# A change to a kernel

A Trainium2 kernel in raw Bass. Each change is traced through the code before it is run; then its result is given, and at the end why.

## The inputs

From the reference program:

~~~python
kernel_name = 'mk_conv_attn_hybrid_d2_conv_nhwc768_r4_42ea50'
~~~

The reference program's inputs, by name, type and shape:

~~~text
x: float32 [8, 16, 16, 192]
L0_conv_n1_w: float32 [192]
L0_conv_n1_b: float32 [192]
L0_conv_qkv_w: float32 [192, 576]
L0_conv_qkv_b: float32 [576]
L0_conv_proj_w: float32 [192, 192]
L0_conv_proj_b: float32 [192]
L0_conv_rel_pos_h: float32 [27, 16]
L0_conv_rel_pos_w: float32 [27, 16]
L0_conv_n2_w: float32 [192]
L0_conv_n2_b: float32 [192]
L0_conv_lin1_w: float32 [192, 768]
L0_conv_lin1_b: float32 [768]
L0_conv_lin2_w: float32 [768, 192]
L0_conv_lin2_b: float32 [192]
L1_attn_W_qkv: float32 [192, 576]
L1_attn_b_qkv: float32 [576]
L1_attn_W_out: float32 [192, 192]
L1_attn_b_out: float32 [192]
L1_ffn_phi: float32 [4, 256, 192]
L1_ffn_w1: float32 [4, 192, 768]
L1_ffn_b1: float32 [4, 768]
L1_ffn_w2: float32 [4, 768, 192]
L1_ffn_b2: float32 [4, 192]
~~~

## The kernel

This version passes the check below. Parts that the changes do not touch are left out, as marked.

~~~python
from contextlib import ExitStack
import concourse.bass as bass
from concourse import mybir
P = 128
F32 = mybir.dt.float32
F32R = mybir.dt.float32r
BF16 = mybir.dt.bfloat16
ALU = mybir.AluOpType
ACT = mybir.ActivationFunctionType
AX = mybir.AxisListType
B, H, W, D = 8, 16, 16, 192
T = H * W
TT = T // P
PAIRS = B // 2
NT = 2 * TT
N = NT * P
R1 = D - P
MLP = 4 * D
MC = MLP // P
WS, NH, HD = 14, 12, 16
G, HG = 3, 4
HP = NH // 2
HALF = WS // 2
QT = HALF * WS
QR = HALF * W
EW = W - WS
EREAL = 2 * H * EW
EPAD = WS * WS - EW * EW
EKEYS = EREAL + EPAD
UH = 2
MAIN = 2 * NH // UH
UNITS = MAIN + NH // UH
OUTS = UNITS // 2
V_BANKS = 7, 6, 5
REL_BANKS = (2, 4, 5, 1), (7, 3, 6, 0)
AH, AD = 3, 64
NE, NS = 4, 256
ST = NE * NS // P
CQ, CK, CV = 0, G * P, 2 * G * P
CL1 = CV + D
CA = CL1 + MLP
CAV = CA + 3 * P
CPHI = CA + 3 * D
CW1 = CPHI + NE * NS
WALL = CW1 + NE * MLP
CHUNK = 256
N1, CQB, CKB, N2, L1B = (2 * G + n for n in (0, 4, 6, 8, 12))
E1B = L1B + MC
NCHUNK = WALL // CHUNK
QKV_CHUNKS = -(-CL1 // CHUNK)
QKV = QKV_CHUNKS * CHUNK
A_CHUNKS = CW1 // CHUNK
L2ROW = 96
VB = 7 * HD
EPS = 1e-5
NEG = -1.0e30
def build(nc, x, xe, wall0, wall1, rel, wp, w2a, w2e, bias_cols, bias_rows, b2r, c_ident, c_keys,
          c_border, c_mask, out):
    with ExitStack() as ctx:
        def sb(name, shape, dt=F32):
            return ctx.enter_context(nc.sbuf_tensor(name, shape, dt))
        def sem(name):
            return ctx.enter_context(nc.semaphore(name))
        xres = sb("xres", [P, B * TT, D])
        ws = sb("ws", [P, 4, CW1], F32R)
        with nc.sbuf_tensor("room", [P, 4 * (WALL - CW1)], F32) as room:
            pass
        wx = sb("wx", [P, 4, WALL - CW1], F32R)
        xs = sb("xs", [P, 3, N + P + 4 * QT], F32R)
        ident = sb("ident", [P, P])
        wproj = sb("wproj", [P, 2, 2, D])
        bcol = sb("bcol", [P, 48])
        brow = sb("brow", [P, 2, D])
        stage = sb("stage", [P, 2, CHUNK])
        st6 = sb("st6", [P, NT + 1, 6])
# ... lines 76 to 78 left out
        xn = sb("xn", [P, NT + 1, 256])
        xt = sb("xt", [P, 2, N + P])
        nm = sb("nm", [P, 2, HG])
        rs = sb("rs", [P, 2, HG])
        cnm = nm.rearrange("p a b -> p (a b)").rearrange("p (a b) -> p a b", b=2)
        AREA = 16640
        area = sb("area", [P, AREA])
        ps = ctx.enter_context(nc.psum_tensor("ps", [P, 8, 512], F32))
        def views(spec):
            got, at = [], 0
            for shape in spec:
                size = 1
                for n in shape:
                    size *= n
                v = area[:, at:at + size]
                if len(shape) == 2:
                    v = v.rearrange("p (a b) -> p a b", b=shape[1])
                elif len(shape) == 3:
                    v = v.rearrange("p (a b c) -> p a b c", b=shape[1], c=shape[2])
                elif len(shape) == 4:
                    v = v.rearrange("p (a b c d) -> p a b c d", b=shape[1], c=shape[2], d=shape[3])
                got.append(v)
                at += size
            assert at <= AREA, at
            return got
# ... lines 104 to 116 left out
        (hT, w2l) = views([(MC, N), (MC, D)])
        CAT = MC * N + MC * D
        (_, cqk, cq2, cv, _, cp, cpt, co) = views([
            (CAT,), (2, 2, N), (2, 2, N), (2 * NT, AH, AD + 1), (376,), (2, 3 * P), (2, 3 * P), (NT, D)])
        CU = 2 * AH
        CUNITS = PAIRS * CU
        (dd, dt_, _, ct, bc, w2x, b2row) = views([
            (2, 2, NE * NS), (4, 2, T), (ST * 2,), (ST, N), (N,), (NE * MC, D), (NE, D)])
        yy = area[:, 0:2 * ST * (D + 1)].rearrange("p (b s d) -> p b s d", b=2, d=D + 1)
        hTd = area[:, 2 * ST * (D + 1):2 * ST * (D + 1) + MC * N].rearrange("p (a b) -> p a b", b=N)
        slots = [ws[:, k, 0:NE * 2 * NS] for k in range(3)]
        dstat = sb("dstat", [P, 5, 2 * ST])
        ncm, csum, rcs = (dstat[:, k, :] for k in range(3))
        pm = dstat[:, 3:5, :].rearrange("p a b -> p (a b)").rearrange("p (n s) -> p n s", s=ST)
        nrm, rrs = sb("nrm", [P, NT]), sb("rrs", [P, NT])
        identb = sb("identb", [P, P], BF16)
        maskb = sb("maskb", [P, P], BF16)
        ot0, ot1 = area[:, AREA - 2 * N:AREA - N], area[:, AREA - N:AREA]
        ld_x, ld_w, ld_c, ld_l2, ld_w2, ld_p, ld_e, ld_q, ld_r = (
            sem(n) for n in ("ld_x", "ld_w", "ld_c", "ld_l2", "ld_w2", "ld_p", "ld_e", "ld_q", "ld_r"))
# ... lines 137 to 140 left out
        ln_mv, ln_rstd, ln_xn, ln_tr, ln_tr_e, ln_xt, ln_xt_e, ln_hi, ln_split = (
            sem(n) for n in ("ln_mv", "ln_rstd", "ln_xn", "ln_tr", "ln_tr_e", "ln_xt", "ln_xt_e", "ln_hi", "ln_split"))
# ... lines 143 to 156 left out
        d_l, d_ra, d_rv, d_rt, d_pm, d_nm, d_bt, d_bc, d_cs, d_ce = (
            sem(n) for n in ("d_l", "d_ra", "d_rv", "d_rt", "d_pm", "d_nm", "d_bt", "d_bc", "d_cs", "d_ce"))
        d_ncm, d_dt, d_rc, d_own, d_dn, d_dtr, d_de, d_da = (
            sem(n) for n in ("d_ncm", "d_dt", "d_rc", "d_own", "d_dn", "d_dtr", "d_de", "d_da"))
        d_st, d_sh, d_ss, d_h, d_gelu, d_y, d_ye, d_o, d_res, stored = (
            sem(n) for n in ("d_st", "d_sh", "d_ss", "d_h", "d_gelu", "d_y", "d_ye", "d_o", "d_res", "stored"))
        mm = nc.tensor.matmul
        def product(out_, wcols, xcols, weights_moving=False):
            x0, x1, x2 = xcols
            c0, c1 = wcols
            w_ = ws[:, :, c0:c1] if c0 < CW1 else wx[:, :, c0 - CW1:c1 - CW1]
            pairs = [(w_[:, 0], x0), (w_[:, 1], x0), (w_[:, 0], x1), (w_[:, 2], x2), (w_[:, 3], x2)]
            for n, (wp_, xp_) in enumerate(pairs):
                l, r = (xp_, wp_) if weights_moving else (wp_, xp_)
                last = mm(out_, l, r, start=n == 0, stop=n == len(pairs) - 1)
            return last
        def xcols(a, b):
            return [xs[:, k, a:b] for k in range(3)]
        def scols(a, b):
            return [s[:, a:b] for s in slots]
        def loop(eng, body):
            with eng.Fori(0, PAIRS - 1) as it:
                body(it, True)
            body(PAIRS - 1, False)
        def unit(u):
            if u < MAIN:
                return QR, 2, 2 * QT, u // HP, u % HP
            return P, 1, EKEYS, None, u - MAIN
        def operands(a):
            return a % 2 * G + a // 2
        from_one = dict(pe=(a_v, a_s, b_y, d_st, d_o, d_y, o_proj), dve=(o_res, b_res, a_on, d_res, d_ye, d_ss),
                        act=(b_gelu, d_gelu, a_pta))
        def start_counts(eng, name):
            for s_ in from_one[name]:
                eng.sem_inc(s_, 1)
        def slot_cols(t, b, h):
            return t.rearrange("p (e b s) -> p e b s", e=NE, b=2)[:, 2 * h:2 * h + 2, b, :]
        gate = [sem(f"gate_{n}") for n in ("pe", "dve", "pool")]
        def gated(eng, n):
            eng.sem_inc(gate[n], 1)
        def position_terms(copy, cols, q):
            got = ps[:, REL_BANKS[cols][q], 0:384].rearrange("p (k a x) -> p a k x", k=4, a=2 * G)
            for r in range(HG):
                rows = slice(64 * (r % 2) + 32 * cols, 64 * (r % 2) + 32 * cols + 32)
                to = qs[rows, r // 2 * 2 * G:(r // 2 + 1) * 2 * G].rearrange("p a (y x) -> p a y x", x=W)
                to = to.rearrange("p a y x -> p a x y") if cols else to
                last = copy(to[:, :, 4 * q:4 * q + 4, :], got[32 * r:32 * r + 32])
            return last
        block = ctx.enter_context(nc.Block())
        @block.sync
        def _(sp):
            sp.dma_start(xres[:, 0:NT, :], x[0:N].rearrange("(t p) d -> p t d", p=P)).then_inc(ld_x, 16)
            sp.dma_start(xedge, xe[0]).then_inc(ld_x, 16)
            for k, wall in enumerate((wall0, wall1)):
                sp.dma_start(first[:, k], wall[:, 0:QKV]).then_inc(ld_q, 16)
            for dst, src in ((ident[:], c_ident), (bcol[:], bias_cols), (brow[:], bias_rows), (kc, c_keys),
                             (kec, c_border), (pt[:, 0, 0, 0:P], c_mask)):
                sp.dma_start(dst, src).then_inc(ld_c, 16)
            sp.wait_ge(setup_pool, 3)
            for r in range(HG):
                q = slice(32 * r, 32 * r + 32)
                sp.dma_start(relt[q, :, q], rel[q]).then_inc(ld_p, 16)
            sp.dma_start(xres[:, NT:, :], x[N:].rearrange("(t p) d -> p t d", p=P)).then_inc(ld_r, 16)
            sp.dma_start(wproj[:], wp).then_inc(ld_r, 16)
            for n in range(1, PAIRS):
                sp.wait_ge(ln_xn, n)
                sp.dma_start(xedge, xe[n]).then_inc(ld_e, 16)
            sp.wait_ge(o_res, 1 + 2 * PAIRS)
            sp.dma_start(w2l, w2a).then_inc(ld_l2, 16)
            sp.wait_ge(o_res, 1 + 4 * PAIRS)
            sp.dma_start(w2x, w2e).then_inc(ld_w2, 16)
            sp.dma_start(b2row, b2r).then_inc(ld_w2, 16)
            for it in range(PAIRS):
                sp.wait_ge(d_res, 1 + NT * (it + 1))
                sp.dma_start(out[it * N:(it + 1) * N].rearrange("(t p) d -> p t d", p=P),
                             xres[:, it * NT:(it + 1) * NT, :]).then_inc(stored, 16)
            sp.wait_ge(stored, 16 * PAIRS)
        @block.gpsimd
        def _(pool):
            nc.gpsimd.memset(mhalf[:], -0.5).then_inc(setup_pool, 1)
            pool.wait_ge(setup_pool, 1)
            nc.gpsimd.memset(ot1[R1:P, :], 1.0).then_inc(setup_pool, 1)
            pool.wait_ge(setup_pool, 2)
            nc.gpsimd.memset(relt.rearrange("p a b -> p (a b)"), 0.0).then_inc(setup_pool, 1)
            pool.wait_ge(setup_pool, 3)
            def norm_scale(f, tiles, k):
                pool.wait_ge(ln_mv, f + 1)
                gated(pool, 2)
                nc.gpsimd.tensor_scalar(rstd[:, 0:tiles], mv[:, 0:tiles, 1], EPS, 1.0, ALU.add, ALU.mult)\
                    .then_inc(pool_own, 1)
                pool.wait_ge(pool_own, k)
                nc.gpsimd.tensor_tensor(rstd[:, 0:tiles], rstd[:, 0:tiles], mhalf[:, 0:tiles], ALU.pow)\
                    .then_inc(ln_rstd, 1)
            def split_chunk(c, k, experts=False, final=False):
                pool.wait_ge(ld_w, (c - QKV_CHUNKS) * 32 + 32)
                gated(pool, 2)
                to, cols = ws, bass.ds(c * CHUNK, CHUNK)
                if experts:
                    to, cols = wx, bass.ds(c * CHUNK - CW1, CHUNK)
                nc.gpsimd.tensor_copy(to[:, 0, cols], stage[:, 0, :]).then_inc(pool_own, 1)
                nc.gpsimd.tensor_copy(to[:, 2, cols], stage[:, 1, :]).then_inc(pool_own, 1)
                pool.wait_ge(pool_own, k + 2)
                nc.gpsimd.tensor_tensor(to[:, 1, cols], stage[:, 0, :], to[:, 0, cols].bitcast(F32), ALU.subtract)\
                    .then_inc(pool_own, 1)
                nc.gpsimd.tensor_tensor(to[:, 3, cols], stage[:, 1, :], to[:, 2, cols].bitcast(F32), ALU.subtract)\
                    .then_inc(pool_own, 1)
                pool.wait_ge(pool_own, k + 4)
                pool.sem_inc(w_split, 1)
                if final:
                    return
                cols2 = bass.ds((c + 1) * CHUNK, CHUNK)
                pool.dma_start(stage[:, 0, :], wall0[:, cols2]).then_inc(ld_w, 16)
                pool.dma_start(stage[:, 1, :], wall1[:, cols2]).then_inc(ld_w, 16)
# ... lines 270 to 275 left out
            assert per * (PAIRS - 1) == rest
            def body(it, nxt, chunks):
                n = 4 * per + 1
                base = it * n + k0
# ... lines 280 to 292 left out
                nc.gpsimd.tensor_copy(kef[:, :, 0:WS * EW].rearrange("p a (y x) -> p a y x", x=EW),
                                      kf[:, :, 0:WS * W].rearrange("p a (y x) -> p a y x", x=W)[:, :, :, WS:W])\
                                          .then_inc(a_kae, 1)
                nc.gpsimd.tensor_copy(kef[:, :, EREAL // 2:EREAL], kf[:, :, WS * W:T]).then_inc(a_kae, 1)
                pool.wait_ge(a_qa, it * 4 + 4)
                pool.wait_ge(a_qw, it * 4 + 4)
                gated(pool, 2)
                nc.gpsimd.tensor_copy(qb[:, :, 0:EREAL // 2].rearrange("p a (y x) -> p a y x", x=EW),
                                      qs.rearrange("p a (y x) -> p a y x", x=W)[:, :, :, WS:W]).then_inc(a_qb, 1)
                nc.gpsimd.tensor_copy(qb[:, :, EREAL // 2:EREAL], qs[:, :, WS * W:T]).then_inc(a_qb, 1)
                if nxt:
                    norm_scale(it + 1, NT + 1, base + 1)
# ... lines 305 to 311 left out
            def dispatch_combine(n):
                for s in range(ST):
                    pool.wait_ge(d_rc, n * ST + s + 1)
                    nc.gpsimd.tensor_tensor(dt_[:, s % 4], dt_[:, s % 4],
                                            rcs[:, 2 * s:2 * s + 2].unsqueeze(2).broadcast_to([P, 2, T]), ALU.mult)\
                        .then_inc(d_dn, 1)
                pool.wait_ge(d_bc, n + 1)
                for s in range(ST):
                    nc.gpsimd.tensor_tensor(ct[:, s, :], ct[:, s, :], bc, ALU.add).then_inc(d_cs, 1)
            for ph in range(1, 4):
                for n in range(PAIRS):
                    if ph == 3 and n:
                        dispatch_combine(n - 1)
                    k1 += 1
                    norm_scale(4 * ph + n, NT, k1)
                    upto = min(NCHUNK, A_CHUNKS + max(0, 4 * ph + n - 4) + 2 * max(0, 4 * ph + n - 8))
                    if ph == 1 and n == 1:
                        pool.wait_ge(o_res, 1 + 2 * PAIRS)
                    while chunk < upto:
                        split_chunk(chunk, k1, experts=chunk >= A_CHUNKS, final=chunk == NCHUNK - 1)
                        k1 += 4
                        chunk += 1
            dispatch_combine(PAIRS - 1)
        @block.vector
        def _(dve):
            V = nc.vector
            start_counts(dve, "dve")
            def tiles_of(n, tiles):
                return [xres[:, n * NT + j, :] for j in range(NT)] + ([xedge] if tiles > NT else [])
            def front_norm(f, n, tiles, used=()):
                front_stats(f, n, tiles)
                front_scale(f, n, tiles, range(tiles), used)
            def front_stats(f, n, tiles):
                xt_ = tiles_of(n, tiles)
                if tiles > NT:
                    dve.wait_ge(ld_e, 16 * n)
                for j in range(tiles):
                    last = V.bn_stats(st6[:, j, :], xt_[j])
                last.then_inc(dve_own, 1)
                dve.wait_ge(dve_own, f + 1)
                gated(dve, 1)
                for j in range(tiles):
                    last = V.bn_aggr(mv[:, j, :], st6[:, j, :])
                last.then_inc(ln_mv, 1)
            def front_scale(f, n, tiles, js, used=()):
                xt_ = tiles_of(n, tiles)
                if js[0] == 0:
                    dve.wait_ge(ln_rstd, f + 1)
                    dve.wait_ge(ln_tr, 2 * f)
                    for s_, v_ in used:
                        dve.wait_ge(s_, v_)
                for j in js:
                    V.tensor_scalar(xn[:, j, 0:D], xt_[j], mv[:, j, 0:1], rstd[:, j:j + 1], ALU.subtract, ALU.mult)
                    last = V.tensor_scalar(xn[:, j, D:256], xt_[j][:, P:D], mv[:, j, 0:1], rstd[:, j:j + 1],
                                           ALU.subtract, ALU.mult)
                if js[-1] == tiles - 1:
                    last.then_inc(ln_xn, 1)
            def front_split(f, tiles, *used, parts=(0, 1, 2)):
                c = tiles * P
                if 0 in parts:
                    dve.wait_ge(ln_xt, 2 * f + 2)
                    if tiles > NT:
                        dve.wait_ge(ln_xt_e, f + 1)
                    for s_, v_ in used:
                        dve.wait_ge(s_, v_)
                    V.tensor_copy(xs[:, 0, 0:c], xt[:, 0, 0:c])
                    V.tensor_copy(xs[:, 2, 0:c], xt[:, 1, 0:c]).then_inc(ln_hi, 1)
                if 1 in parts:
                    dve.wait_ge(ln_hi, f + 1)
                    V.tensor_tensor(xs[:, 1, 0:c], xt[:, 0, 0:c], xs[:, 0, 0:c].bitcast(F32), ALU.subtract)
                if 2 in parts:
                    V.tensor_tensor(xs[R1:P, 2, 0:c], xt[R1:P, 1, 0:c], xs[R1:P, 2, 0:c].bitcast(F32), ALU.subtract)\
                        .then_inc(ln_split, 1)
            def residual(it, banks, ready, n0, done):
                for b in range(2):
                    dve.wait_ge(ready, 2 * n0 + b + 2)
                    rows = xres[:, bass.ds(it * NT + 2 * b, 2), :]
                    V.tensor_tensor(rows, ps[:, banks[b], 0:2 * D].rearrange("p (t d) -> p t d", d=D), rows,
                                    ALU.add).then_inc(done, 1)
            def heads(v_):
                return v_.rearrange("p a (b c) -> p a b c", c=HD)[:, :, 0:5:4, :]
            dve.wait_ge(ld_x, 32)
# ... lines 394 to 436 left out
                def sums(d):
                    dve.wait_ge(a_o, it * OUTS + d + 1)
                    n = 2 * QR if 2 * d < MAIN else P
                    V.reciprocal(den[:, d % 2, 0:n], ps[:, 6 + d % 2, 0:n]).then_inc(a_own, 1)
# ... lines 441 to 486 left out
            def body_b(it, nxt):
                front_norm(it + (PAIRS + 1), it + 1 if nxt else 0, NT)
                front_split(it + (PAIRS + 1), NT, (b_h, MC * it + MC))
                residual(it, (4, 5), b_y, it, b_res)
# ... lines 491 to 493 left out
            def front_low(f, used):
                for s_, v_ in used:
                    dve.wait_ge(s_, v_)
                dve.wait_ge(ln_xt, 2 * f + 1)
                V.tensor_tensor(xs[:, 1, 0:N], ps[:, 7, :], xs[:, 0, 0:N].bitcast(F32), ALU.subtract).then_inc(ln_hi, 1)
                dve.wait_ge(ln_xt, 2 * f + 2)
                V.tensor_tensor(xs[R1:P, 2, 0:N], ps[R1:P, 6, :], xs[R1:P, 2, 0:N].bitcast(F32), ALU.subtract)\
                    .then_inc(ln_split, 1)
            def values_out(j, b, bank):
                dve.wait_ge(c_v, 2 * j + b + 1)
                for t in range(2):
                    last = V.tensor_tensor(cv[:, j % 2 * NT + 2 * b + t, :, 0:AD],
                                           ps[:, bank, t * D:t * D + D].rearrange("p (h c) -> p h c", c=AD),
                                           brow[:, 1, :].rearrange("p (h c) -> p h c", c=AD), ALU.add)
                last.then_inc(c_ve, 1)
            def maxima(w):
                dve.wait_ge(c_s, w + 1)
                if w >= 4:
                    dve.wait_ge(c_p, w - 3)
                V.reduce_max(cnm[:, w % 4, 0:1], ps[:, w % 3, 0:P], AX.X, negate=True)
                V.reduce_max(cnm[:, w % 4, 1:2], ps[:, w % 3, P:3 * P], AX.X, negate=True).then_inc(c_nm, 1)
            def normal(w):
                it, u = divmod(w, CU)
                b, h = divmod(u, AH)
                dve.wait_ge(c_o, w + 1)
                if it and h == 0:
                    dve.wait_ge(o_tr, 2 * it + b - 1)
                po = ps[:, 5, 0:2 * (AD + 1)].rearrange("p (t c) -> p t c", c=AD + 1)
                V.reciprocal(rs[:, w % 2, 0:2], po[:, :, AD]).then_inc(c_own, 1)
                dve.wait_ge(c_own, w + 1)
                V.tensor_tensor(co[:, 2 * b:2 * b + 2, AD * h:AD * h + AD], po[:, :, 0:AD],
                                rs[:, w % 2, 0:2].unsqueeze(2).broadcast_to([P, 2, AD]), ALU.mult).then_inc(c_on, 1)
            def image_residual(it, b):
                dve.wait_ge(o_proj, 2 * (PAIRS + it) + b + 2)
                rows = xres[:, it * NT + 2 * b:it * NT + 2 * b + 2, :]
                V.tensor_tensor(rows, ps[:, 7, 0:2 * D].rearrange("p (t d) -> p t d", d=D), rows, ALU.add)\
                    .then_inc(o_res, 1)
            def front_of(j):
                return 2 * PAIRS + j, j % PAIRS, NT
# ... lines 533 to 558 left out
            def body_d(it, nxt):
                for s in range(ST + 5):
                    if s < ST:
                        if s % 2:
                            dve.wait_ge(d_l, it * ST + s + 1)
                            V.tensor_copy(ct[:, s, :], ps[:, s % 4, :]).then_inc(d_rv, 1)
                        dve.wait_ge(d_rv if s % 2 else d_ra, it * 4 + s // 2 + 1)
                        V.tensor_reduce(ncm[:, 2 * s:2 * s + 2], ct[:, s, :].rearrange("p (b t) -> p b t", b=2),
                                        AX.X, ALU.max, negate=True).then_inc(d_ncm, 1)
                    if 2 <= s < ST + 2:
                        v = s - 2
# ... lines 570 to 572 left out
                        V.tensor_reduce(pm[:, :, v], ps[:, 4 + v % 2, :].rearrange("p (n c) -> p n c", c=P),
                                        AX.X, ALU.max).then_inc(d_pm, 1)
                    if s == ST + 1:
                        dve.wait_ge(d_pm, it * ST + ST)
                        V.tensor_reduce(nrm[:], pm, AX.X, ALU.max, negate=True).then_inc(d_nm, 1)
                    if s >= 5 and s % 2 == 0:
                        dve.wait_ge(d_dtr, it * ST + s - 4)
                        V.tensor_copy(dd[:, :, :, (s - 5) * P:(s - 4) * P],
                                      ps[:, 7, :].rearrange("p (b j c) -> p b j c", b=2, c=P)).then_inc(d_de, 1)
                dve.wait_ge(d_bt, it + 1)
                V.tensor_copy(bc, ps[:, 4, :]).then_inc(d_bc, 1)
                for h in range(2):
                    for b in range(2):
                        dve.wait_ge(d_sh, it * 4 + 2 * h + b + 1)
                        bank = 4 * h + 2 * b
                        V.tensor_tensor(slot_cols(slots[1], b, h), ps[:, bank, :].rearrange("p (e s) -> p e s", e=2),
                                        slot_cols(slots[0], b, h).bitcast(F32), ALU.subtract)
                        V.tensor_tensor(slot_cols(slots[2], b, h)[R1:P],
                                        ps[R1:P, bank + 1, :].rearrange("p (e s) -> p e s", e=2),
                                        slot_cols(slots[2], b, h)[R1:P].bitcast(F32), ALU.subtract).then_inc(d_ss, 1)
                if nxt:
                    front_norm(it + (3 * PAIRS + 1), it + 1, NT, [(d_st, 1 + 4 * it + 4)])
                for e in range(NE):
                    for b in range(2):
                        dve.wait_ge(d_y, 1 + it * 2 * NE + 2 * e + b + 1)
                        if e + b == 0:
                            V.memset(yy[:, :, :, D:D + 1], 1.0)
                        V.tensor_tensor(yy[:, b, 2 * e:2 * e + 2, 0:D],
                                        ps[:, 4 + b, 0:2 * D].rearrange("p (s d) -> p s d", d=D),
                                        b2row[:, e, :].unsqueeze(1).broadcast_to([P, 2, D]), ALU.add).then_inc(d_ye, 1)
                    if nxt and e == 3:
                        front_split(it + (3 * PAIRS + 1), NT, (d_l, ST * it + ST))
                for k in range(2):
                    dve.wait_ge(d_o, 1 + it * 2 + k + 1)
                    po = ps[:, 6 + k, 0:2 * (D + 1)].rearrange("p (t c) -> p t c", c=D + 1)
                    V.reciprocal(rrs[:, 2 * k:2 * k + 2], po[:, :, D]).then_inc(d_own, 1)
                    dve.wait_ge(d_own, it * 2 + k + 1)
                    for t in range(2):
                        xt_ = xres[:, it * NT + 2 * k + t, :]
                        V.scalar_tensor_tensor(xt_, po[:, t, 0:D], rrs[:, 2 * k + t:2 * k + t + 1], xt_,
                                               ALU.mult, ALU.add).then_inc(d_res, 1)
            loop(dve, body_d)
        @block.scalar
        def _(act):
            A = nc.scalar
            start_counts(act, "act")
            def front_turned(f, tiles, affine):
                for k in range(3 if tiles > NT else 2):
                    front_turned_part(f, affine, k)
            def front_turned_part(f, affine, k):
                def norm(k):
                    if not affine:
                        return {}
                    return dict(scale=bcol[:, affine + k:affine + k + 1], bias=bcol[:, affine + 2 + k:affine + 3 + k])
                if k == 0:
                    act.wait_ge(ln_split, f)
                if k < 2:
                    act.wait_ge(ln_tr, 2 * f + k + 1)
                    A.activation(xt[:, k, 0:N], ps[:, 7, :], ACT.Identity, **norm(k)).then_inc(ln_xt, 1)
                else:
                    act.wait_ge(ln_tr_e, f + 1)
                    for k in range(2):
                        last = A.activation(xt[:, k, N:N + P], ps[:, 7, k * P:k * P + P], ACT.Identity, **norm(k))
                    last.then_inc(ln_xt_e, 1)
# ... lines 637 to 654 left out
            last.then_inc(setup_act, 1)
            def body_a(it, nxt):
                for g in range(G):
                    act.wait_ge(a_q, it * G + g + 1)
# ... lines 659 to 695 left out
            def body_b(it, nxt):
                act.wait_ge(b_y, 1 + it * 2)
                for m in range(MC):
                    act.wait_ge(b_h, it * MC + m + 1)
                    A.activation(hT[:, m, :], ps[:, m % 4, :], ACT.Gelu, bias=bcol[:, L1B + m:L1B + m + 1])\
                        .then_inc(b_gelu, 1)
                front_turned(it + (PAIRS + 1), NT, N2 if nxt else 0)
# ... lines 703 to 718 left out
            def exponentials(w):
                act.wait_ge(c_nm, w + 1)
                if w >= 2:
                    act.wait_ge(c_t, w - 1)
                A.activation(cp[:, w % 2, 0:P], ps[:, w % 3, 0:P], ACT.Exp, bias=cnm[:, w % 4, 0:1])
                A.activation(cp[:, w % 2, P:3 * P], ps[:, w % 3, P:3 * P], ACT.Exp, bias=cnm[:, w % 4, 1:2])\
                    .then_inc(c_p, 1)
            def turned_out(w):
                act.wait_ge(c_t, w + 1)
                if w >= 2:
                    act.wait_ge(c_o, w - 1)
                A.activation(cpt[:, w % 2, :], ps[:, 3 + w % 2, 0:3 * P], ACT.Copy).then_inc(c_pt, 1)
            def front_high(f, k, last_v):
                if k == 0:
                    act.wait_ge(c_v, last_v)
                act.wait_ge(ln_tr, 2 * f + k + 1)
                A.activation(xs[:, 2 * k, 0:N], ps[:, 7 - k, :], ACT.Copy).then_inc(ln_xt, 1)
            def image_out(it, b):
                act.wait_ge(o_tr, 2 * it + b + 1)
                if it:
                    act.wait_ge(o_proj, 2 * (PAIRS + it - 1) + b + 2)
                A.activation(ot0[:, T * b:T * b + T], ps[:, 7, 0:T], ACT.Copy)
                A.activation(ot1[0:R1, T * b:T * b + T], ps[0:R1, 7, T:2 * T], ACT.Copy).then_inc(o_ta, 1)
# ... lines 742 to 763 left out
            def body_d(it, nxt):
                for s in range(ST + 4):
                    if s < ST and s % 2 == 0:
                        act.wait_ge(d_l, it * ST + s + 1)
                        A.activation(ct[:, s, :], ps[:, s % 4, :], ACT.Copy).then_inc(d_ra, 1)
                    if 1 <= s <= ST:
                        v = s - 1
# ... lines 771 to 783 left out
                for h in range(2):
                    for b in range(2):
                        act.wait_ge(d_st, 1 + it * 4 + 2 * h + b + 1)
                        bank = 4 * h + 2 * b
                        A.activation(slot_cols(slots[0], b, h), ps[:, bank, :].rearrange("p (e s) -> p e s", e=2), ACT.Copy)
                        A.activation(slot_cols(slots[2], b, h), ps[:, bank + 1, :].rearrange("p (e s) -> p e s", e=2),
                                     ACT.Copy).then_inc(d_sh, 1)
                for e in range(NE):
                    if nxt and e in (1, 2):
                        front_turned_part(it + (3 * PAIRS + 1), 0, e - 1)
                    act.wait_ge(d_y, 1 + it * 2 * NE + 2 * e)
                    for m in range(MC):
                        act.wait_ge(d_h, it * NE * MC + e * MC + m + 1)
                        A.activation(hTd[:, m, :], ps[:, (e * MC + m) % 4, :], ACT.Gelu_apprx_tanh,
                                     bias=bcol[:, E1B + e * MC + m:E1B + e * MC + m + 1]).then_inc(d_gelu, 1)
                for s in range(ST):
                    act.wait_ge(d_cs, it * ST + s + 1)
                    A.activation(ct[:, s, :], ct[:, s, :], ACT.Exp).then_inc(d_ce, 1)
            loop(act, body_d)
        @block.tensor
        def _(pe):
            tr = nc.tensor.transpose
            start_counts(pe, "pe")
            def front_turn(f, tiles):
                for k in range(3 if tiles > NT else 2):
                    front_turn_part(f, k)
            def front_turn_part(f, k, *free):
                if k == 0:
                    pe.wait_ge(ln_xn, f + 1)
                    for s_, v_ in free:
                        pe.wait_ge(s_, v_)
                pe.wait_ge(ln_xt, 2 * f + k)
                if k < 2:
                    for j in range(NT):
                        last = tr(ps[:, 7, j * P:j * P + P], xn[:, j, k * P:k * P + P], ident[:])
                    last.then_inc(ln_tr, 1)
                else:
                    for k in range(2):
                        last = tr(ps[:, 7, k * P:k * P + P], xn[:, NT, k * P:k * P + P], ident[:])
                    last.then_inc(ln_tr_e, 1)
# ... lines 824 to 828 left out
            def scores_full(u, i, h):
                for t in range(2):
                    for k in range(UH):
                        q = slice(64 * k, 64 * k + 64)
                        keys = ka[q, operands(h), i, :].rearrange("p (y x) -> p y x", x=W)[:, 0:WS, 0:WS]
                        last = mm(ps[0:QR, UH * (u % 2) + k, 2 * QT * t:2 * QT * t + 2 * QT],
                                  qs[q, 2 * operands(h) + i, QR * t:QR * t + QR], keys, start=True, stop=True)
                return last
            def scores_border(u, h):
                for i in range(2):
                    for k in range(UH):
                        q = slice(64 * k, 64 * k + 64)
                        last = mm(ps[64 * i:64 * i + 64, UH * (u % 2) + k, 0:EKEYS],
                                  qb[q, 2 * operands(h) + i, :], kae[q, operands(h), i, :], start=True, stop=True)
                return last
# ... lines 844 to 859 left out
            def queries(g):
                product(ps[:, g, :], (CQ + g * P, CQ + g * P + P), xcols(0, N)).then_inc(a_q, 1)
# ... lines 862 to 945 left out
            def project(which, banks):
                for j in range(NT):
                    dst = ps[:, banks[j // 2], (j % 2) * D:(j % 2) * D + D]
                    mm(dst, ot0[:, j * P:j * P + P], wproj[:, which, 0, :], start=True, stop=False)
                    last = mm(dst, ot1[0:R1 + 1, j * P:j * P + P], wproj[0:R1 + 1, which, 1, :], start=False, stop=True)
                    if j % 2:
                        last.then_inc(o_proj, 1)
# ... lines 953 to 983 left out
            def keys(j, k, bank):
                product(ps[:, bank, :], (CA + k * P, CA + k * P + P), xcols(0, N)).then_inc(c_qk, 1)
            def image_values(b, bank):
                for t in range(2):
                    at = (2 * b + t) * P
                    last = product(ps[:, bank, t * D:t * D + D], (CAV, CAV + D), xcols(at, at + P), True)
                last.then_inc(c_v, 1)
# ... lines 991 to 1008 left out
            def turning(w):
                if w < 2:
                    pe.wait_ge(c_ve, w + 1)
                else:
                    pe.wait_ge(c_pt, w - 1)
                pe.wait_ge(c_p, w + 1)
                for k in range(3):
                    last = tr(ps[:, 3 + w % 2, k * P:k * P + P], cp[:, w % 2, k * P:k * P + P], ident[:])
                last.then_inc(c_t, 1)
# ... lines 1018 to 1030 left out
            def image_turn(it, b):
                pe.wait_ge(c_on, CU * it + AH * b + AH)
                for t in range(2):
                    tr(ps[:, 7, t * P:t * P + P], co[:, 2 * b + t, 0:P], ident[:])
                for t in range(2):
                    last = tr(ps[0:R1, 7, T + t * P:T + t * P + P], co[:, 2 * b + t, P:D], ident[:])
                last.then_inc(o_tr, 1)
            def image_project(it, b):
                pe.wait_ge(o_ta, 2 * it + b + 1)
                for j in (2 * b, 2 * b + 1):
                    dst = ps[:, 7, (j % 2) * D:(j % 2) * D + D]
                    mm(dst, ot0[:, j * P:j * P + P], wproj[:, 1, 0, :], start=True, stop=False)
                    last = mm(dst, ot1[0:R1 + 1, j * P:j * P + P], wproj[0:R1 + 1, 1, 1, :], start=False, stop=True)
                last.then_inc(o_proj, 1)
            def next_turn(f, k):
                for n in range(NT):
                    last = tr(ps[:, 7 - k, n * P:n * P + P], xn[:, n, k * P:k * P + P], ident[:])
                last.then_inc(ln_tr, 1)
# ... lines 1049 to 1111 left out
            def body_d(it, nxt):
                pe.wait_ge(ln_split, it + (3 * PAIRS + 1))
                def to_slots(b, h):
                    for part in range(2):
                        for j in range(2):
                            last = mm(ps[:, 4 * h + 2 * b + part, :], xn[:, 2 * b + j, part * P:part * P + P],
                                      dd[:, b, j, 512 * h:512 * h + 512], start=j == 0, stop=j == 1)
                    last.then_inc(d_st, 1)
                for s in range(ST + 4):
                    if s < ST:
                        if s >= 4:
                            pe.wait_ge(d_rv if s % 2 else d_ra, it * 4 + s // 2 - 1)
                        product(ps[:, s % 4, :], (CPHI + s * P, CPHI + s * P + P), xcols(0, N)).then_inc(d_l, 1)
                    if 1 <= s <= ST:
                        v = s - 1
# ... lines 1127 to 1154 left out
                pe.wait_ge(d_bc, it + 1)
                pe.wait_ge(d_de, it * 4 + 4)
                pe.wait_ge(d_da, it * 4 + 4)
                gated(pe, 0)
                for b in range(2):
                    to_slots(b, 1)
                pe.wait_ge(ld_w2, 32)
                pe.wait_ge(w_split, NCHUNK - QKV_CHUNKS)
                pe.wait_ge(d_ss, 1 + it * 4 + 2)
                for e in range(NE):
                    for m in range(MC):
                        if e == 0 and m == 2:
                            pe.wait_ge(d_ss, 1 + it * 4 + 4)
                        pe.wait_ge(d_gelu, 1 + it * NE * MC + max(0, e * MC + m - 3))
                        product(ps[:, (e * MC + m) % 4, :], (CW1 + (e * MC + m) * P, CW1 + (e * MC + m) * P + P),
                                scols(512 * e, 512 * e + 512)).then_inc(d_h, 1)
                    pe.wait_ge(d_gelu, 1 + it * NE * MC + e * MC + MC - 1)
                    pe.wait_ge(d_ye, 1 + it * 2 * NE + 2 * e)
                    for b in range(2):
                        for s in range(2):
                            for m in range(MC):
                                if b + s == 0 and m == MC - 1:
                                    pe.wait_ge(d_gelu, 1 + it * NE * MC + e * MC + MC)
                                last = mm(ps[:, 4 + b, s * D:s * D + D], hTd[:, m, b * T + s * P:b * T + s * P + P],
                                          w2x[:, e * MC + m, :], start=m == 0, stop=m == MC - 1)
                        last.then_inc(d_y, 1)
                    if nxt and e < 2:
                        front_turn_part(it + (3 * PAIRS + 1), e)
                pe.wait_ge(d_ye, 1 + it * 2 * NE + 2 * NE - 2)
                for n in range(NT):
                    for s in range(ST):
                        if n == 0:
                            pe.wait_ge(d_ce, it * ST + s + 1)
                        if n == 0 and s == ST - 2:
                            pe.wait_ge(d_ye, 1 + it * 2 * NE + 2 * NE)
                        last = mm(ps[:, 6 + n // 2, (n % 2) * (D + 1):(n % 2 + 1) * (D + 1)], ct[:, s, n * P:n * P + P],
                                  yy[:, n // 2, s, :], start=s == 0, stop=s == ST - 1)
                    if n % 2:
                        last.then_inc(d_o, 1)
            loop(pe, body_d)
INPUTS = ("x", "xe", "wall0", "wall1", "rel", "wp", "w2a", "w2e", "bias_cols", "bias_rows", "b2r", "c_ident", "c_keys",
# ... lines 1196 to 1203 left out
    def spread(w):
        out = np.zeros((w.shape[0], G, HG, 32), f)
        out[..., 0:HD] = w.reshape(-1, G, HG, HD)
        return out.reshape(w.shape[0], G * P)
# ... lines 1208 to 1237 left out
    def key(y, xx, y0=0, y1=0, x0=0, x1=0):
        got = np.zeros((2, 64), f)
        got[:, HD + y % WS] = got[:, 32 + HD + xx % WS] = 1
        got[:, 30], got[:, 31], got[:, 62], got[:, 63] = y0 * NEG, y1 * NEG, x0 * NEG, x1 * NEG
        return got.reshape(P)
    def real(y, xx):
        if y < WS and xx < WS:
            return key(y, xx)
        return key(y, xx, y0=y >= WS, y1=y < WS, x0=xx >= WS, x1=xx < WS)
# ... lines 1247 to 1256 left out
        w2e=v["f_w2"].reshape(NE * MC, P, D).transpose(1, 0, 2), bias_cols=cols,
# ... lines 1258 to 1261 left out
def kernel(**inputs):
    import concourse.bacc as bacc
    from concourse.bass_utils import run_bass_kernel_spmd
    laid = lay_out(inputs)
    nc = bacc.Bacc("TRN2", target_bir_lowering=False, num_devices=1)
    args = {k: nc.dram_tensor("in_" + k, laid[k].shape, F32, kind="ExternalInput").ap() for k in INPUTS}
    out = nc.dram_tensor("out", (B * T, D), F32, kind="ExternalOutput").ap()
    build(nc, **args, out=out)
    r = run_bass_kernel_spmd(nc, [{"in_" + k: laid[k] for k in INPUTS}], core_ids=[0])
    return r.results[0]["out"].reshape(B, H, W, D)
~~~

## The check

Each version is built for the chip and then run in the instruction-level simulator with its race detector on. The run must end, and the outputs must be finite and agree with the reference within bounds. A version can fail by a data race, a semaphore race, a deadlock, NaN or inf, wrong values, a read of memory that it has not written, or a refusal by the build. The simulator fills memory that was never written with NaN and refuses most reads of bytes that still belong to an earlier tile.

## Change 1, to the kernel above

~~~diff
--- before.py
+++ after.py
@@ -66,6 +66,8 @@
         with nc.sbuf_tensor("room", [P, 4 * (WALL - CW1)], F32) as room:
             pass
         wx = sb("wx", [P, 4, WALL - CW1], F32R)
+        with nc.sbuf_tensor("xplain", [P, 3, N + P + 4 * QT], F32) as xplain:
+            pass
         xs = sb("xs", [P, 3, N + P + 4 * QT], F32R)
         ident = sb("ident", [P, P])
         wproj = sb("wproj", [P, 2, 2, D])
@@ -82,7 +84,9 @@
         rs = sb("rs", [P, 2, HG])
         cnm = nm.rearrange("p a b -> p (a b)").rearrange("p (a b) -> p a b", b=2)
         AREA = 16640
-        area = sb("area", [P, AREA])
+        with nc.sbuf_tensor("area", [P, AREA], F32) as area:
+            pass
+        rounded = sb("rounded", [P, AREA], F32R)
         ps = ctx.enter_context(nc.psum_tensor("ps", [P, 8, 512], F32))
         def views(spec):
             got, at = [], 0
@@ -120,10 +124,17 @@
             (CAT,), (2, 2, N), (2, 2, N), (2 * NT, AH, AD + 1), (376,), (2, 3 * P), (2, 3 * P), (NT, D)])
         CU = 2 * AH
         CUNITS = PAIRS * CU
-        (dd, dt_, _, ct, bc, w2x, b2row) = views([
+        (dd, dt_, _, ct, bc, _, b2row) = views([
             (2, 2, NE * NS), (4, 2, T), (ST * 2,), (ST, N), (N,), (NE * MC, D), (NE, D)])
         yy = area[:, 0:2 * ST * (D + 1)].rearrange("p (b s d) -> p b s d", b=2, d=D + 1)
-        hTd = area[:, 2 * ST * (D + 1):2 * ST * (D + 1) + MC * N].rearrange("p (a b) -> p a b", b=N)
+        hh = rounded[:, 2 * ST * (D + 1):2 * ST * (D + 1) + MC * N].rearrange("p (a b) -> p a b", b=N)
+        W2AT = 4 * NE * NS + 8 * T + 2 * ST + ST * N + N
+        hf = [xplain[:, k, N:2 * N] for k in range(3)]
+        w2f, w2s = (v_[:, W2AT:W2AT + NE * MC * D].rearrange("p (e m h d) -> p e m h d", e=2, m=MC, h=2) for v_ in (area, rounded))
+        def low(m):
+            if m < 4:
+                return ws[:, 3, m * N:m * N + N].rearrange("p (b t) -> p b t", b=2)
+            return ws[:, 2 * m - 8:2 * m - 6, NE * 2 * NS:NE * 2 * NS + T]
         slots = [ws[:, k, 0:NE * 2 * NS] for k in range(3)]
         dstat = sb("dstat", [P, 5, 2 * ST])
         ncm, csum, rcs = (dstat[:, k, :] for k in range(3))
@@ -160,6 +171,8 @@
             sem(n) for n in ("d_ncm", "d_dt", "d_rc", "d_own", "d_dn", "d_dtr", "d_de", "d_da"))
         d_st, d_sh, d_ss, d_h, d_gelu, d_y, d_ye, d_o, d_res, stored = (
             sem(n) for n in ("d_st", "d_sh", "d_ss", "d_h", "d_gelu", "d_y", "d_ye", "d_o", "d_res", "stored"))
+        d_hh, d_hl, d_yo, ld_b2, w2_hi, w2_lo, ld_w2_even, ld_w2_odd = (
+            sem(n) for n in ("d_hh", "d_hl", "d_yo", "ld_b2", "w2_hi", "w2_lo", "ld_w2_even", "ld_w2_odd"))
         mm = nc.tensor.matmul
         def product(out_, wcols, xcols, weights_moving=False):
             x0, x1, x2 = xcols
@@ -224,9 +237,17 @@
             sp.wait_ge(o_res, 1 + 2 * PAIRS)
             sp.dma_start(w2l, w2a).then_inc(ld_l2, 16)
             sp.wait_ge(o_res, 1 + 4 * PAIRS)
-            sp.dma_start(w2x, w2e).then_inc(ld_w2, 16)
-            sp.dma_start(b2row, b2r).then_inc(ld_w2, 16)
+            sp.dma_start(b2row, b2r).then_inc(ld_b2, 16)
+            def raw_w2(k):
+                if k >= 2:
+                    sp.wait_ge(d_y, 1 + 4 * (k - 1))
+                sp.dma_start(w2f[:, k % 2, :, 1, :], w2e[:, k % NE * MC:k % NE * MC + MC, :])\
+                    .then_inc((ld_w2_even, ld_w2_odd)[k % 2], 16)
+            for k in range(2):
+                raw_w2(k)
             for it in range(PAIRS):
+                for k in range(NE * it + 2, min(NE * it + 6, NE * PAIRS)):
+                    raw_w2(k)
                 sp.wait_ge(d_res, 1 + NT * (it + 1))
                 sp.dma_start(out[it * N:(it + 1) * N].rearrange("(t p) d -> p t d", p=P),
                              xres[:, it * NT:(it + 1) * NT, :]).then_inc(stored, 16)
@@ -318,6 +339,12 @@
                 pool.wait_ge(d_bc, n + 1)
                 for s in range(ST):
                     nc.gpsimd.tensor_tensor(ct[:, s, :], ct[:, s, :], bc, ALU.add).then_inc(d_cs, 1)
+            def split_w2(k):
+                pool.wait_ge((ld_w2_even, ld_w2_odd)[k % 2], 16 * (k // 2 + 1))
+                hi, lo = w2s[:, k % 2, :, 0, :], w2f[:, k % 2, :, 1, :]
+                nc.gpsimd.tensor_copy(hi, lo).then_inc(w2_hi, 1)
+                pool.wait_ge(w2_hi, k + 1)
+                nc.gpsimd.tensor_tensor(w2s[:, k % 2, :, 1, :], lo, hi.bitcast(F32), ALU.subtract).then_inc(w2_lo, 1)
             for ph in range(1, 4):
                 for n in range(PAIRS):
                     if ph == 3 and n:
@@ -331,11 +358,17 @@
                         split_chunk(chunk, k1, experts=chunk >= A_CHUNKS, final=chunk == NCHUNK - 1)
                         k1 += 4
                         chunk += 1
+                    if ph == 3:
+                        for k in range(max(0, NE * n - 2), NE * n + 2):
+                            split_w2(k)
             dispatch_combine(PAIRS - 1)
+            for k in range(NE * PAIRS - 2, NE * PAIRS):
+                split_w2(k)
         @block.vector
         def _(dve):
             V = nc.vector
             start_counts(dve, "dve")
+            dve.sem_inc(d_hl, 3)
             def tiles_of(n, tiles):
                 return [xres[:, n * NT + j, :] for j in range(NT)] + ([xedge] if tiles > NT else [])
             def front_norm(f, n, tiles, used=()):
@@ -590,16 +623,31 @@
                         V.tensor_tensor(slot_cols(slots[2], b, h)[R1:P],
                                         ps[R1:P, bank + 1, :].rearrange("p (e s) -> p e s", e=2),
                                         slot_cols(slots[2], b, h)[R1:P].bitcast(F32), ALU.subtract).then_inc(d_ss, 1)
+                front = it + (3 * PAIRS + 1), it + 1, NT
                 if nxt:
-                    front_norm(it + (3 * PAIRS + 1), it + 1, NT, [(d_st, 1 + 4 * it + 4)])
+                    front_stats(*front)
                 for e in range(NE):
-                    for b in range(2):
-                        dve.wait_ge(d_y, 1 + it * 2 * NE + 2 * e + b + 1)
-                        if e + b == 0:
-                            V.memset(yy[:, :, :, D:D + 1], 1.0)
-                        V.tensor_tensor(yy[:, b, 2 * e:2 * e + 2, 0:D],
-                                        ps[:, 4 + b, 0:2 * D].rearrange("p (s d) -> p s d", d=D),
-                                        b2row[:, e, :].unsqueeze(1).broadcast_to([P, 2, D]), ALU.add).then_inc(d_ye, 1)
+                    for m in range(MC):
+                        n = it * NE * MC + e * MC + m
+                        dve.wait_ge(d_gelu, 1 + n + 1)
+                        if m == 0:
+                            dve.wait_ge(d_y, 1 + it * 4 * NE + 4 * e)
+                        f_ = hf[(e * MC + m) % 3].rearrange("p (b t) -> p b t", b=2)
+                        h_ = hh[:, m, :].rearrange("p (b t) -> p b t", b=2)
+                        V.tensor_copy(h_, f_).then_inc(d_hh, 1)
+                        dve.wait_ge(d_hh, n + 1)
+                        V.tensor_tensor(low(m), f_, h_.bitcast(F32), ALU.subtract).then_inc(d_hl, 1)
+                    if e == 0:
+                        dve.wait_ge(ld_b2, 16)
+                        V.memset(yy[:, :, :, D:D + 1], 1.0)
+                    for g in range(4):
+                        dve.wait_ge(d_y, 1 + it * 4 * NE + 4 * e + g + 1)
+                        y_ = yy[:, g // 2, 2 * e + g % 2, 0:D]
+                        V.tensor_tensor(y_, ps[:, 4 + g % 2, 0:D], b2row[:, e, :], ALU.add).then_inc(d_yo, 1)
+                        dve.wait_ge(d_yo, it * 4 * NE + 4 * e + g + 1)
+                        V.tensor_tensor(y_, ps[:, 4 + g % 2, D:2 * D], y_, ALU.add).then_inc(d_ye, 1)
+                    if nxt and e < 2:
+                        front_scale(*front, range(2 * e, 2 * e + 2), [(d_st, 1 + 4 * it + 4)])
                     if nxt and e == 3:
                         front_split(it + (3 * PAIRS + 1), NT, (d_l, ST * it + ST))
                 for k in range(2):
@@ -789,13 +837,15 @@
                         A.activation(slot_cols(slots[2], b, h), ps[:, bank + 1, :].rearrange("p (e s) -> p e s", e=2),
                                      ACT.Copy).then_inc(d_sh, 1)
                 for e in range(NE):
-                    if nxt and e in (1, 2):
-                        front_turned_part(it + (3 * PAIRS + 1), 0, e - 1)
-                    act.wait_ge(d_y, 1 + it * 2 * NE + 2 * e)
                     for m in range(MC):
+                        if nxt and e == 3 and m == 2:
+                            front_turned_part(it + (3 * PAIRS + 1), 0, 0)
                         act.wait_ge(d_h, it * NE * MC + e * MC + m + 1)
-                        A.activation(hTd[:, m, :], ps[:, (e * MC + m) % 4, :], ACT.Gelu_apprx_tanh,
+                        act.wait_ge(d_hl, it * NE * MC + e * MC + m + 1)
+                        A.activation(hf[(e * MC + m) % 3], ps[:, (e * MC + m) % 4, :], ACT.Gelu_apprx_tanh,
                                      bias=bcol[:, E1B + e * MC + m:E1B + e * MC + m + 1]).then_inc(d_gelu, 1)
+                if nxt:
+                    front_turned_part(it + (3 * PAIRS + 1), 0, 1)
                 for s in range(ST):
                     act.wait_ge(d_cs, it * ST + s + 1)
                     A.activation(ct[:, s, :], ct[:, s, :], ACT.Exp).then_inc(d_ce, 1)
@@ -1158,35 +1208,53 @@
                 gated(pe, 0)
                 for b in range(2):
                     to_slots(b, 1)
-                pe.wait_ge(ld_w2, 32)
                 pe.wait_ge(w_split, NCHUNK - QKV_CHUNKS)
                 pe.wait_ge(d_ss, 1 + it * 4 + 2)
+                def hidden(e, m):
+                    if e == 0 and m == 2:
+                        pe.wait_ge(d_ss, 1 + it * 4 + 4)
+                    pe.wait_ge(d_gelu, 1 + it * NE * MC + max(0, e * MC + m - 3))
+                    product(ps[:, (e * MC + m) % 4, :], (CW1 + (e * MC + m) * P, CW1 + (e * MC + m) * P + P),
+                            scols(512 * e, 512 * e + 512)).then_inc(d_h, 1)
+                def outputs(e, g):
+                    b, s = g // 2, g % 2
+                    if 4 * e + g >= 2:
+                        pe.wait_ge(d_ye, 1 + it * 4 * NE + 4 * e + g - 1)
+                    to = ps[:, 4 + s, 0:2 * D]
+                    for m, part in ((0, 0), (0, 1), (1, 0), (1, 1), (2, 0), (2, 1), (3, 0), (3, 1), (4, 0), (4, 1), (5, 1), (5, 0)):
+                        if part == 0:
+                            if g == 0:
+                                pe.wait_ge(d_hh, it * NE * MC + e * MC + m + 1)
+                                gated(pe, 0)
+                            last = mm(to, hh[:, m, b * T + s * P:b * T + s * P + P],
+                                      w2s[:, e % 2, m].rearrange("p h d -> p (h d)"), start=m == 0, stop=m == MC - 1)
+                        else:
+                            if g == 0:
+                                pe.wait_ge(d_hl, 3 + it * NE * MC + e * MC + m + 1)
+                                gated(pe, 0)
+                            mm(to[:, 0:D], low(m)[:, b, s * P:s * P + P], w2s[:, e % 2, m, 0, :], start=False, stop=False)
+                    last.then_inc(d_y, 1)
                 for e in range(NE):
-                    for m in range(MC):
-                        if e == 0 and m == 2:
-                            pe.wait_ge(d_ss, 1 + it * 4 + 4)
-                        pe.wait_ge(d_gelu, 1 + it * NE * MC + max(0, e * MC + m - 3))
-                        product(ps[:, (e * MC + m) % 4, :], (CW1 + (e * MC + m) * P, CW1 + (e * MC + m) * P + P),
-                                scols(512 * e, 512 * e + 512)).then_inc(d_h, 1)
-                    pe.wait_ge(d_gelu, 1 + it * NE * MC + e * MC + MC - 1)
-                    pe.wait_ge(d_ye, 1 + it * 2 * NE + 2 * e)
-                    for b in range(2):
-                        for s in range(2):
-                            for m in range(MC):
-                                if b + s == 0 and m == MC - 1:
-                                    pe.wait_ge(d_gelu, 1 + it * NE * MC + e * MC + MC)
-                                last = mm(ps[:, 4 + b, s * D:s * D + D], hTd[:, m, b * T + s * P:b * T + s * P + P],
-                                          w2x[:, e * MC + m, :], start=m == 0, stop=m == MC - 1)
-                        last.then_inc(d_y, 1)
-                    if nxt and e < 2:
-                        front_turn_part(it + (3 * PAIRS + 1), e)
-                pe.wait_ge(d_ye, 1 + it * 2 * NE + 2 * NE - 2)
+                    for m in range(2 if e else 0, MC):
+                        hidden(e, m)
+                    if e + 1 < NE:
+                        for m in range(2):
+                            hidden(e + 1, m)
+                    pe.wait_ge(w2_lo, it * NE + e + 1)
+                    gated(pe, 0)
+                    for g in range(4):
+                        outputs(e, g)
+                    if nxt and e >= 2:
+                        front_turn_part(it + (3 * PAIRS + 1), e - 2)
+                pe.wait_ge(d_ye, 1 + it * 4 * NE + 4 * NE - 4)
                 for n in range(NT):
                     for s in range(ST):
                         if n == 0:
                             pe.wait_ge(d_ce, it * ST + s + 1)
                         if n == 0 and s == ST - 2:
-                            pe.wait_ge(d_ye, 1 + it * 2 * NE + 2 * NE)
+                            pe.wait_ge(d_ye, 1 + it * 4 * NE + 4 * NE)
+                        if nxt and n == 2 and s == 0:
+                            pe.wait_ge(ln_xt, 2 * (it + (3 * PAIRS + 1)) + 2)
                         last = mm(ps[:, 6 + n // 2, (n % 2) * (D + 1):(n % 2 + 1) * (D + 1)], ct[:, s, n * P:n * P + P],
                                   yy[:, n // 2, s, :], start=s == 0, stop=s == ST - 1)
                     if n % 2:
~~~

### Trace

**Step 1, the hunks.**
- `xplain` (F32) is opened and closed just before `xs` (F32R); `area` is opened and closed before `rounded` (F32R).
- New views: `hh`, `hf` (three slots), `w2f`/`w2s` at `W2AT`, and `low(m)` in `ws`.
- Eight semaphores are added: `d_hh, d_hl, d_yo, ld_b2, w2_hi, w2_lo, ld_w2_even, ld_w2_odd`.
- SP: `b2row` goes on `ld_b2`; expert weights are loaded per expert into two halves.
- Pool: `split_w2(k)`. DVE: `d_hl` starts at 3, it splits hidden values and evacuates four groups per expert (banks 4, 5), and the front is spread over experts.
- ACT: GELU goes into `hf`; front parts move to e=3, m=2 and after the experts.
- PE: `hidden`, `outputs`, front turns at e=2,3, new `d_ye` counts, and a wait before bank 7.

**Step 2, addresses.** N=512, ST=8, D=192. The area offsets are `dd` 0..4096, `dt_` to 6144, 16 words to 6160, `ct` to 10256, `bc` to 10768, weights to 15376, `b2row` to 16144. `W2AT` = 4096+2048+16+4096+512 = 10768, which matches. Its size 2·6·2·192 = 4608 also matches. `yy` ends at 3088 and `hh` is 3088..6160, as `hTd` was. `hf` takes 512..1024 of 1032 in each `xs` row; the phase D front uses 0..512. The new aliases replace tensors of equal size, in the manner of `room` and `wx`, so the total does not grow.

**Step 3, does `low` hit live weights?** CPHI=2304 and CW1=3328. `low(0..3)` is `ws[:,3,0:2048]`; `low(4)` and `low(5)` use columns 2048..2304 of planes 0,1 and 2,3. The slots use planes 0..2, columns 0..2048. Phi starts at 2304, and the expert weights are in `wx`. The older weights below 2304 were read by PE in earlier phases. The first `low` write follows `d_gelu`, hence `d_h`, hence those matmuls. Disjoint and ordered. The alias definitions in lines 104 to 116 are left out.

**Step 4, the `hf` ring.** ACT at index n waits `d_hl >= n+1`. With 3 initial counts, n=0,1,2 pass; n=3 needs 4, so low 0 is complete; n=23 needs 24, so low 20 is. Next iteration, n=24 uses slot 0, and 24 divides by 3. The copy into `hh` precedes the subtraction through `wait_ge(d_hh, n + 1)`, so both reads of a slot end before reuse. DVE reads after `d_gelu >= n+2`, which with the initial 1 means GELU n is complete.

**Step 5, `hh` and `low` reuse.** At m=0 DVE waits `d_y >= 1+16it+4e`. For e=1, it=0 that is 5, all four groups of expert 0. The increment sits on each group's last matmul, and the Trainium skill's TensorE page states that matmuls complete in program order. For the first write, `dd` under `hh` was read by `to_slots`, which PE finished before the first `d_h`. PE's reads wait `d_hh` at n+1 and `d_hl` at 3+n+1; both are right.

**Step 6, PSUM accumulation.** Each group starts with a 384-column hi × (hi, lo) product with `start=True`. Low products add to columns 0..192 with `start=False`. The order ends `(5,1),(5,0)`, so `stop` falls on the last one. The next group in a bank begins only after evacuation: at index i=4e+g PE waits `d_ye >= 1+16it+i-1`, so group i-2 is out (i=2 needs 2; i=15 needs 15). For i=0,1 banks 4 and 5 were last used by `to_slots`, closed by `d_ss >= 1+4it+4` in `hidden(0,2)`. DVE adds both halves with a `d_yo` wait between; counts 1, 2, ..., 16 per iteration agree.

**Step 7, hidden banks.** Index i waits for GELU i-4. The lookahead `hidden(1,0)` and `(1,1)` are indices 6 and 7, needing GELUs 2 and 3. Indices 12 and 13 need 8 and 9; GELU 9 needs low 6, made by DVE in expert 1 after `outputs(0)`. PE has already passed those, so no circle forms.

**Step 8, weight loading.** `raw_w2(k)` waits `d_y >= 1+4(k-1)`: k=2 needs 5 (expert 0 done), k=5 needs 17, k=15 needs 57 (expert 13 done). That is exactly when half k%2 is free. SP trips are k=2..5, 6..9, 10..13, 14..15. Pool waits `16*(k//2+1)` on the parity semaphore. Can two loads share it in flight? Load k+2 needs expert k finished, which needed split k, which needed load k to land. One is in flight. The hi copy is fenced by `w2_hi`; the subtraction is elementwise in place; PE waits `w2_lo >= 4it+e+1`. The operands of the `outputs` matmuls are F32R, written by F32R-output instructions on DVE or Pool in SBUF.

**Step 9, does Pool deadlock?** Trip n=0: `norm_scale(12)`, splits 0 and 1, whose loads need only `o_res` 17. Trip 1: `dispatch_combine(0)`, `norm_scale(13)`, splits 2..5. PE's e=2 in iteration 0 needs split 2; Pool needs `d_rc`, `d_bc` and `ln_mv` 14, and `front_stats` runs before DVE's expert loop. Split 5 waits `d_y` 17, reached without later Pool work. The last splits, 14 and 15, follow `dispatch_combine(3)`, which needs only `d_rc` and `d_bc`. It closes.

**Step 10, front order.** `front_scale` covers tiles 0,1 at e=0 after `d_st`, and 2,3 at e=1 with `ln_xn`. PE turns part 0 after outputs of e=2; ACT takes it at e=3, m=2, before GELU (3,2), whose hidden product PE issues after the turn. Part 1 turns after outputs of e=3, needing `ln_xt` 2f+1, already given. ACT drains it before the exponentials; DVE's split follows. Bank 7 is rewritten at n=2, after `ln_xt` 2f+2. No cycle and no bank clash.

**Step 11, the final product.** `d_ye` 1+16it+12 covers s<6 and 1+16it+16 covers s=6,7. `yy`'s ones column is set before the first `d_yo`; `ld_b2` 16 precedes the first bias read. Before, `ld_w2` 32 was PE's guard for both loads; `w2_lo` and `ld_b2` replace it.

**Step 12, left-out lines.** The middle of `body_d` on PE, ACT and DVE is left out and is not judged. The three split products drop only lo·lo, so values stay close.

**Step 13, weighing.** No fault was found. The riskiest access is the reload of a `w2f` half under PE's reads of the previous expert, closed by `sp.wait_ge(d_y, 1 + 4 * (k - 1))`. Next is the `hf` ring, closed by the `d_hl` wait. The forecast is that it passes, with the remaining doubt in aliases and waits in the left-out lines.

Verdict before the run: it passes the check (chance of passing: 84 in 100).

### Result

The version passed the check. It also gave the right result on a Trainium2 chip.

## Why change 1 passed

A near version failed with a semaphore race:

~~~text
SemaphoreRace: Pool (I-523) waits for semaphore $104 ld_w2 >= 16, which can be met by SP (I-79) (incremented it to 16) and also by SP (I-80) (incremented it to 32): on hardware the wait may pass after either.
~~~

From that version to this one:

~~~diff
--- before.py
+++ after.py
@@ -172,6 +172,6 @@
         d_st, d_sh, d_ss, d_h, d_gelu, d_y, d_ye, d_o, d_res, stored = (
             sem(n) for n in ("d_st", "d_sh", "d_ss", "d_h", "d_gelu", "d_y", "d_ye", "d_o", "d_res", "stored"))
-        d_hh, d_hl, d_yo, ld_b2, w2_hi, w2_lo = (
-            sem(n) for n in ("d_hh", "d_hl", "d_yo", "ld_b2", "w2_hi", "w2_lo"))
+        d_hh, d_hl, d_yo, ld_b2, w2_hi, w2_lo, ld_w2_even, ld_w2_odd = (
+            sem(n) for n in ("d_hh", "d_hl", "d_yo", "ld_b2", "w2_hi", "w2_lo", "ld_w2_even", "ld_w2_odd"))
         mm = nc.tensor.matmul
         def product(out_, wcols, xcols, weights_moving=False):
@@ -242,5 +242,6 @@
                 if k >= 2:
                     sp.wait_ge(d_y, 1 + 4 * (k - 1))
-                sp.dma_start(w2f[:, k % 2, :, 1, :], w2e[:, k % NE * MC:k % NE * MC + MC, :]).then_inc(ld_w2, 16)
+                sp.dma_start(w2f[:, k % 2, :, 1, :], w2e[:, k % NE * MC:k % NE * MC + MC, :])\
+                    .then_inc((ld_w2_even, ld_w2_odd)[k % 2], 16)
             for k in range(2):
                 raw_w2(k)
@@ -340,5 +341,5 @@
                     nc.gpsimd.tensor_tensor(ct[:, s, :], ct[:, s, :], bc, ALU.add).then_inc(d_cs, 1)
             def split_w2(k):
-                pool.wait_ge(ld_w2, 16 * (k + 1))
+                pool.wait_ge((ld_w2_even, ld_w2_odd)[k % 2], 16 * (k // 2 + 1))
                 hi, lo = w2s[:, k % 2, :, 0, :], w2f[:, k % 2, :, 1, :]
                 nc.gpsimd.tensor_copy(hi, lo).then_inc(w2_hi, 1)
~~~

The weak place is the pair of raw weight loads. `for k in range(2): raw_w2(k)` issues loads 0 and 1 with no wait between them. In the near version both raised `ld_w2`, and `split_w2(0)` waited for 16. The message says that this wait can be met by SP I-79 or SP I-80. They are loads 0 and 1: in the near version only `raw_w2` raises `ld_w2`, and the counts 16 and 32 are its first two increments. The DMA page gives the rule: engines of one DMA finish independently, so two in flight on one semaphore can fill a count before the first has landed. It asks for one semaphore per in-flight slot. Pool could then have split a half still being written; that effect on a chip is not run.

This version picks `(ld_w2_even, ld_w2_odd)[k % 2]` in the load and in the wait. The next load on the same semaphore is k+2, and `sp.wait_ge(d_y, 1 + 4 * (k - 1))` holds it until expert k is finished: 5 for load 2, 57 for load 15. PE reached that expert's `outputs` only after `pe.wait_ge(w2_lo, it * NE + e + 1)`, so split k had already consumed load k. Each count `16 * (k // 2 + 1)` therefore has one possible source, and the half is free when it is overwritten.

The trace in hindsight. The forecast was right. Step 8 decided it: it asked whether two loads can share a parity semaphore in flight and closed this through `d_y`, the expert and `w2_lo`, the very fault that the near version shows. Recounted: the SP trips 2..5, 6..9, 10..13, 14..15; the waits 5, 17 and 57; the `hf` ring; the `d_ye` counts; the area offsets. All agree with the code. The passing result settles, for the checker, the doubt over aliases and over the left-out middle of `body_d` named in steps 3 and 12; the matching chip run supports this without proving every order.

To carry over. When one bulk DMA is divided into prefetched loads into alternating buffers and each wait is for one load, check that loads that can be in flight together have separate completion semaphores, and that the next load on a semaphore is held until the previous load on it has landed or the previous load's consumer has passed its wait.
